# A change to a kernel

A Trainium2 kernel in raw Bass. Each change is traced through the code before it is run; then its result is given, and at the end why.

## The inputs

From the reference program:

~~~python
kernel_name = 'mk_gps_d1_gnn_r32_6e814c'
~~~

The reference program's inputs, by name, type and shape:

~~~text
x: float32 [3125, 256]
src: int32 [50000]
dst: int32 [50000]
L0_gnn_W: float32 [8, 256, 256]
L0_gnn_att_src: float32 [8, 256]
L0_gnn_att_dst: float32 [8, 256]
L0_gnn_bias_gat: float32 [8, 256]
L0_gnn_gate_weights: float32 [8]
L0_gnn_ln_gamma: float32 [256]
L0_gnn_ln_beta: float32 [256]
L0_gnn_Wo: float32 [256, 256]
L0_gnn_bo: float32 [256]
L0_mix_w_norm1: float32 [256]
L0_mix_w_qkv: float32 [256, 768]
L0_mix_w_out: float32 [256, 256]
L0_mix_b_out: float32 [256]
L0_mix_w_norm2: float32 [256]
L0_ffn_gate_w: float32 [256, 16]
L0_ffn_gate_b: float32 [16]
L0_ffn_w1: float32 [16, 256, 512]
L0_ffn_b1: float32 [16, 512]
L0_ffn_w2: float32 [16, 512, 256]
L0_ffn_b2: float32 [16, 256]
L0_ffn_gamma: float32 [256]
L0_ffn_beta: float32 [256]
~~~

## The kernel

This version passes the check below. Parts that the changes do not touch are left out, as marked.

~~~python
from contextlib import ExitStack
import concourse.bass as bass
from concourse import mybir
P = 128
N, D, H = 3125, 256, 8
KD = D // P
NT = -(-N // P)
NP = NT * P
LAST = N - (NT - 1) * P
NE = 50000
CHUNKS = -(-NE // P)
DW = P // H
WINDOWS = -(-N // DW)
STEPS = CHUNKS + WINDOWS - 1
G, HG = 16, 8
GROUPS = -(-STEPS // G)
SJ = -(-(GROUPS * G) // P)
SP_ = SJ * P
ONE, AS = D, D + 1
# ... lines 20 to 27 left out
HD = D // QH
E, F, FK = 16, 512, 512 // P
# ... lines 30 to 37 stand in the diff
I32, U32 = mybir.dt.int32, mybir.dt.uint32
ALU = mybir.AluOpType
ACT = mybir.ActivationFunctionType
AX = mybir.AxisListType
ds = bass.ds
class Count:
    def __init__(self, sem, n=1, base=0):
        self.sem, self.n, self.base = sem, n, base
    def at(self, t, k=None):
        return self.base + t * self.n + (self.n if k is None else k)
    def again(self, tiles):
        return Count(self.sem, self.n, self.at(tiles - 1))
    def then(self, tiles, n=1):
        return Count(self.sem, n, self.at(tiles - 1))
def wait(eng, count, t, k=None):
    v = count.at(t, k)
    if not isinstance(v, int) or v > 0:
        eng.wait_ge(count.sem, v)
def pipeline(eng, n, stages, U=2, extra=2, between=None):
    L = max(lag for lag, _ in stages)
    start = L + extra
    turns = (n - start) // U
    for tau in range(start):
        for lag, stage in stages:
            if 0 <= tau - lag < n:
                t = tau - lag
                stage(t, t % U, t // U)
    if between:
        between()
    with eng.Fori(0, turns) as i:
        for u in range(U):
            for lag, stage in stages:
                t = start + u - lag
                stage(i * U + t, t % U, i + t // U)
    for tau in range(start + turns * U, n + L):
        for lag, stage in stages:
            if 0 <= tau - lag < n:
                t = tau - lag
                stage(t, t % U, t // U)
def tile(T, t, lo, hi):
    return T[:, t, lo:hi] if isinstance(t, int) else T[:, ds(t, 1), lo:hi].rearrange("p t f -> p (t f)")
def col(T, t, n=1):
    return T[:, t * n:t * n + n] if isinstance(t, int) else T[:, ds(t * n, n)]
def row(T, t):
    return T[t * P:(t + 1) * P, :] if isinstance(t, int) else T[ds(t * P, P), :]
def at_row(ap):
    return bass.IndirectOffsetOnAxis(ap=ap, axis=0)
class Line:
    def __init__(self, sem):
        self.sem, self.n = sem, 0
    def on(self, eng):
        self.eng = eng
        return self
    def do(self, ins):
        ins.then_inc(self.sem, 1)
        self.n += 1
        self.eng.wait_ge(self.sem, self.n)
class Loads:
    def __init__(self, sem):
        self.sem, self.n = sem, 0
    def expect(self, n):
        self.n += n
    def wait(self, eng, but=0):
        eng.wait_ge(self.sem, 16 * (self.n - but))
def build(nc, a, out):
    with ExitStack() as top:
        def dram(name, shape, dt=F32):
            return nc.dram_tensor(name, shape, dt, kind="Internal").ap()
        def sb(name, shape, dt=F32, ctx=top):
            return ctx.enter_context(nc.sbuf_tensor(name, shape, dt))
        def ps(ctx, name, shape=(P, 512)):
            return ctx.enter_context(nc.psum_tensor(name, list(shape), F32))
        def sem(name):
# ... lines 111 to 120 stand in the diff
        o += 16 + SJ
        tile_win, dst_no = cst[:, o:o + 2 * NT].rearrange("p (j t) -> p j t", t=NT), cst[:, o + 2 * NT:o + 2 * NT + 1]
# ... lines 123 to 125 left out
        from_end, part_row = cst[:, o:o + E], cst[:, o + E:o + 2 * E]
        o += 2 * E
        minus, same_head = cst[:, o:o + P], cst[:, o + P:o + 2 * P]
# ... lines 129 to 141 stand in the diff
        qT = qT_x2.rearrange("p (k n) -> p k n", k=KD)
# ... lines 143 to 153 left out
        consts = Loads(sem("consts_loaded"))
        moves = Loads(sem("sp_moved"))
        s_gate = sem("s_gate")
# ... lines 157 to 166 left out
        with ExitStack() as ctx:
# ... lines 168 to 222 left out
            with nc.Block() as block:
                @block.sync
                def _(sp):
                    sp.dma_start(cst[:, :], a["cst"][:, :]).then_inc(consts.sem, 16)
# ... lines 227 to 236 left out
                    def store(t, c, r):
                        wait(sp, a_sb, t)
                        sp.sem_inc(s_gate, 1)
                        wait(sp, copied, t)
                        sp.sem_inc(s_gate, 1)
                        sp.dma_start(row(node_rows, t), tile(xna, t, 0, RW)).then_inc(moves.sem, 16)
# ... lines 243 to 375 left out
                def _(dve):
                    line = v_chain.on(dve)
                    dve.memset(eps[:, 0:1], LN_EPS)
                    dve.memset(eps[:, 1:2], RMS_EPS)
                    dve.memset(eps[:, 2:3], 0.0)
# ... lines 381 to 387 stand in the diff
                    dve.wait_ge(ends_ps, 2)
                    for j in range(SJ):
                        line.do(dve.tensor_scalar(junk[:, :], pE[:, 0:C1], step_no[:, j:j + 1], None, ALU.is_lt, ALU.add, accum_out=cs[:, 0, j:j + 1]))
# ... lines 391 to 523 left out
            after = sb("after", [P, P], ctx=ctx)
# ... lines 525 to 542 left out
            has = sb("has", [P, SJ, DW], ctx=ctx)
            mm_ = sb("mm", [P, SJ, P], ctx=ctx)
# ... lines 545 to 572 left out
            lm_in, chain_ps, share, rs_ps = qk_sb.then(NT), a_sb.then(NT, 2), Count(sem("share"), 2), kv_done.then(NT)
# ... lines 574 to 937 left out
                    def store(i):
                        def stage(g):
                            k = 2 * g + i
                            for q in range(PARTS):
                                wait(sp, acced, g, i * HG + (q + 1) * HP)
                                sp.dma_start(agg_rows[k * HG + q * HP:k * HG + (q + 1) * HP, :, :].rearrange("s p f -> p s f"),
                                             acc[:, k % VA, q * HP:(q + 1) * HP, 0:D]).then_inc(s_agg[k % VA], 16)
                        return stage
# ... lines 946 to 967 left out
        y_all = sb("y_all", [P, NT, D], ctx=node_ctx)
        al = sb("al", [P, 2, NT, H], ctx=node_ctx)
        with ExitStack() as ctx:
# ... lines 971 to 977 left out
            md_win = dram("md_win", (2 * P * DW, 2 * H))
# ... lines 979 to 989 stand in the diff
            AG = sb("AG", [P, 2, H, D], ctx=ctx)
# ... lines 991 to 994 left out
            gtb = sb("gtb", [P, E], ctx=ctx)
# ... lines 996 to 1007 stand in the diff
            yt = sb("yt", [P, 2, D], ctx=ctx)
            yT = sb("yT", [P, 2, KD, P], ctx=ctx)
            pA = [ps(ctx, f"pa{i}") for i in range(4)]
            pW, pG, pX, pY = ps(ctx, "pW_"), ps(ctx, "pG_"), ps(ctx, "pX_"), ps(ctx, "pY_")
            consts.expect(4 + KD)
            s_AG, s_xo = [sem(f"s_AG{c}") for c in range(2)], [sem(f"s_xo{c}") for c in range(2)]
            lr_in, own_in, agg_in, aT_ps = Count(sem("lr_in")), Count(sem("own_in")), Count(sem("agg_in")), Count(sem("aT_ps"), 4)
            aT_a, aT_v, w_ps = Count(sem("aT_a"), 2), Count(sem("aT_v"), 2), Count(sem("w_ps"))
            nT_ps, nT_sb, g_ps, yT_ps, yT_sb = (Count(sem(n)) for n in ("nT_ps", "nT_sb", "g_ps", "yT_ps", "yT_sb"))
            s_scat = [sem(f"s_scat{c}") for c in range(2)]
            xt = sb("xt", [P, 2, D], ctx=ctx)
# ... lines 1019 to 1025 stand in the diff
            y_sum, y_mom, y_std, y_inv, y_out = y_norm = norm_counts("y")
            def clear(eng, half):
                eng.wait_ge(zero_in, 3)
# ... lines 1029 to 1035 stand in the diff
                    sp.dma_start(wn2[:, :], a["mix_w_norm2"].partition_broadcast(P)).then_inc(consts.sem, 16)
                    sp.wait_ge(s_mdw, 32)
# ... lines 1038 to 1040 left out
                    sp.dma_start(mdg[:, :, :, :], md_win[0:NP, :].rearrange("(t p) (i h) -> p t i h", p=P, h=H)).then_inc(moves.sem, 16)
                    moves.expect(1)
                    for k in range(KD):
                        sp.dma_start(W[:, k, :, :], a["W"][:, k * P:(k + 1) * P, :].rearrange("h p d -> p h d")).then_inc(consts.sem, 16)
# ... lines 1045 to 1071 stand in the diff
                        wait(pool, agg_in, t - 2)
                        pool.sem_inc(s_gate, 1)
                        pool.tensor_copy(lr[:, c:c + 1], col(last_row, t)).then_inc(lr_in.sem, 1)
                        wait(pool, lr_in, t)
                        pool.sem_inc(s_gate, 1)
                        pool.indirect_dma_start(AG[:, c, :, :].rearrange("p h f -> p (h f)"), None,
                                                agg_rows.rearrange("s (d h) f -> (s d) (h f)", h=H), at_row(lr[:, c:c + 1])).then_inc(s_AG[c], 16)
                    def with_bias(t, c, r):
# ... lines 1080 to 1082 left out
                    def with_x(t, c, r):
# ... lines 1084 to 1090 left out
                        pool.sem_inc(s_gate, 1)
                        pool.tensor_tensor(tile(x2, t, 0, D), tile(x2, t, 0, D), hw[:, c, :], ALU.add).then_inc(x_sum.sem, 1)
                        wait(pool, x_sum, t, 3)
                        pool.sem_inc(s_gate, 1)
                        pool.tensor_tensor(tile(x2, t, 0, D), tile(x2, t, 0, D), xt[:, c, :], ALU.add).then_inc(x_sum.sem, 1)
# ... lines 1096 to 1118 stand in the diff
                    act.wait_ge(al_in, 1)
                    act.activation(es[:, 2:4, :, :], es[:, 2:4, :, :], ACT.Exp).then_inc(al_ex, 1)
                    act.wait_ge(al_done, 1)
                    def scaled(t, c, r):
# ... lines 1123 to 1129 left out
                    def own_rows(t, c, r):
# ... lines 1131 to 1141 left out
                    def root(i, counts):
                        def stage(t, c, r):
                            wait(act, counts[1], t)
                            act.activation(st[:, c, i, 7:8], st[:, c, i, 7:8], ACT.Sqrt, bias=eps[:, 0:1]).then_inc(counts[2].sem, 1)
                        return stage
# ... lines 1147 to 1150 left out
                    def copy_y(t, c, r):
# ... lines 1152 to 1154 left out
                    def keep_y(t, c, r):
                        wait(act, y_out, t)
                        act.sem_inc(s_gate, 1)
                        act.activation(tile(y_all, t, 0, D), yt[:, c, :], ACT.Copy).then_inc(y_kept.sem, 1)
                    def move_y(t, c, r):
                        wait(act, y_kept, t)
# ... lines 1161 to 1174 stand in the diff
                    consts.wait(pe)
# ... lines 1176 to 1228 left out
                def _(dve):
                    def neighbours(lo, hi):
                        def stage(t, c, r):
                            if lo == 0:
                                dve.wait_ge(s_AG[c], (r + 1) * 16)
                                wait(dve, own_in, t)
                            for h in range(lo, hi):
                                ins = dve.scalar_tensor_tensor(out=own[:, c, h, :], in0=AG[:, c, h, :], scalar=al[:, 0, t, h:h + 1] if isinstance(t, int) else al[:, 0, ds(t, 1), h:h + 1].rearrange("p t h -> p (t h)"),
                                                               in1=own[:, c, h, :], op0=ALU.mult, op1=ALU.add)
                            if hi == H:
                                ins.then_inc(agg_in.sem, 1)
                        return stage
# ... lines 1241 to 1272 left out
                    def normalise(i, counts):
                        def stage(t, c, r):
                            wait(dve, counts[3], t)
                            if i:
                                wait(dve, yT_ps, t - 2)
                                wait(dve, y_kept, t - 2)
                            dve.tensor_scalar(yt[:, c, :] if i else res[:, c, :], source(i, t, c), st[:, c, i, 6:7], st[:, c, i, 7:8],
                                              ALU.subtract, ALU.mult).then_inc(counts[4].sem, 1)
                        return stage
                    def logits(t, c, r):
                        wait(dve, lg_ps, t)
                        wait(dve, rank_ps, t - 2)
                        dve.tensor_tensor(lgt[:, c, 0, :], pY[:, D:D + E], gtb[:, :], ALU.add).then_inc(lg_in.sem, 1)
                    def top(i):
# ... lines 1287 to 1293 stand in the diff
                                wait(dve, pick_kept, t - 2)
                            wait(dve, picked, t, i)
                            if step == 0:
                                ins = dve.tensor_reduce(value(k), lgt[:, c, k, :], AX.X, ALU.max)
# ... lines 1298 to 1306 stand in the diff
                                wait(dve, rank_ps, t - 1)
                                ins = dve.tensor_tensor(both[:, c, :], one_hot(0), one_hot(1), ALU.add)
                            ins.then_inc(picked.sem, 1)
                        return stage
                    def place(i):
                        def stage(t, c, r):
                            wait(dve, placed, t, i)
                            if i == 0:
                                wait(dve, rank_ps, t)
                                wait(dve, placed, t - 1)
                                ins = dve.tensor_tensor(tk[:, c, 1, :], pY[:, D + E:D + 2 * E], used[:, :], ALU.add)
                            elif i == 1:
                                ins = dve.tensor_tensor(used[:, :], pY[:, D + 2 * E:D + 3 * E], used[:, :], ALU.add)
                            elif i == 2:
                                ins = dve.tensor_tensor(prod2[:, c, :, :], tk[:, c, 1, :].unsqueeze(1).to_broadcast([P, 2, E]),
                                                        pick[:, c, 0:2 * E].rearrange("p (k e) -> p k e", k=2), ALU.mult)
                            elif i == 3:
                                ins = dve.tensor_reduce(pick[:, c, 2 * E:2 * E + 2], prod2[:, c, :, :], AX.X, ALU.add)
                            else:
                                if not isinstance(r, int) or r > 0:
                                    dve.wait_ge(s_scat[c], r * 32)
                                if isinstance(t, int) and t == NT - 1:
                                    ins = dve.scalar_tensor_tensor(out=slot_x[:, c, :], in0=pick[:, c, 2 * E:2 * E + 2], scalar=is_node, in1=spare_row, op0=ALU.mult, op1=ALU.add)
                                else:
# ... lines 1331 to 1336 stand in the diff
                    dve.reciprocal(ms[:, :], ms[:, :]).then_inc(scale_in, 1)
# ... lines 1338 to 1351 left out
                    PICK, L = [(7, top(i)) for i in range(10)], [(8, place(i)) for i in range(5)]
# ... lines 1353 to 1359 stand in the diff
                    dve.sem_inc(free_in, 1)
                    line.do(dve.tensor_tensor(te[:, 0, :], used[:, :], part_row, ALU.subtract))
                    line.do(dve.tensor_scalar(ti[:, :], te[:, 0, :], float(P - 1), None, ALU.add))
                    line.do(dve.tensor_scalar(ti[:, :], ti[:, :], 7, None, ALU.arith_shift_right))
                    line.do(dve.tensor_copy(te[:, 0, :], ti[:, :]))
                    line.do(dve.tensor_tensor_scan(te[:, 1, :], ones[:, 0:E], te[:, 0, :], 0.0, ALU.mult, ALU.add))
# ... lines 1366 to 1381 stand in the diff
        w2 = sb("w2", [P, E, FK, D], ctx=experts_ctx)
# ... lines 1383 to 1386 left out
        def load_weights(eng, e):
            eng.dma_start(w1[:, e, :, :], a["ffn_w1"][e, :, :].rearrange("(k p) f -> p k f", p=P)).then_inc(s_w[e % WS], 16)
            eng.dma_start(w2[:, e, :, :], a["ffn_w2"][e, :, :].rearrange("(k p) f -> p k f", p=P)).then_inc(s_w[e % WS], 16)
# ... lines 1390 to 1414 stand in the diff
                return eng.value_load(expert_of[0:1, j:j + 1] if isinstance(j, int) else expert_of[0:1, ds(j, 1)], min_val=0, max_val=E - 1)
# ... lines 1416 to 1431 stand in the diff
                    load_weights(sp, 0)
                    sp.dma_start(b1[:, :, :], a["ffn_b1"][:, :, :]).then_inc(consts.sem, 16)
# ... lines 1434 to 1446 left out
                    sp.dma_start(gb[:, :], a["ffn_gamma"].partition_broadcast(P)).then_inc(consts.sem, 16)
# ... lines 1448 to 1454 stand in the diff
                    sp.wait_ge(s_out, 16 * NT)
# ... lines 1456 to 1470 stand in the diff
                        e = expert(act, j)
                        wait(act, he_ps, j)
                        wait(act, ye_ps, j - 2)
                        act.sem_inc(s_gate, 1)
                        for f in range(FK):
# ... lines 1476 to 1499 stand in the diff
                        wait(pe, xeT_sb, j)
# ... lines 1501 to 1515 left out
                def _(dve):
# ... lines 1517 to 1520 left out
                    def take_w1(j, c, r):
# ... lines 1522 to 1526 left out
                    def add_b2(j, c, r):
                        if isinstance(j, int) and j == 0:
                            dve.wait_ge(b2_in, b2_from + 16)
                        e = expert(dve, j)
                        wait(dve, ye_ps, j)
# ... lines 1532 to 1591 stand in the diff
    p = np.arange(P)
    same_step = (p[:, None] // DW == np.arange(HG)[None, :]).repeat(H, axis=1)
    same_window = p[:, None] % (P // DW) == p[None, :] // DW
    window_in_tile = (np.arange(2)[None, :, None] * P + p[:, None, None]) // (P // DW) == np.arange(NT)[None, None, :]
    window_in_tile = window_in_tile.reshape(P, 2 * NT)
    parts = [np.eye(P), p[:, None] < p[None, :], np.ones((P, P)), same_window, np.tile(np.arange(16), (P, 1)),
# ... lines 1598 to 1605 stand in the diff
    g = {k: np.asarray(v) for k, v in inputs.items()}
    x = np.zeros((NP, D), g["x"].dtype)
# ... lines 1608 to 1621 left out
    a["tile_no"] = np.arange(TILES, dtype=np.float32).reshape(1, -1)
# ... lines 1623 to 1635 left out
~~~

## The check

Each version is built for the chip and then run in the instruction-level simulator with its race detector on. The run must end, and the outputs must be finite and agree with the reference within bounds. A version can fail by a data race, a semaphore race, a deadlock, NaN or inf, wrong values, a read of memory that it has not written, or a refusal by the build. The simulator fills memory that was never written with NaN and refuses most reads of bytes that still belong to an earlier tile.

## Change 1, to the kernel above

~~~diff
--- before.py
+++ after.py
@@ -30,8 +30,8 @@
 TILES = (2 * N + E * (P - 1)) // P
 SLOTS = TILES * P
 PART = NP + P
-REC = 2 * E + 5
-XW = D + 4
+REC = 2 * E + 4
+XW = D + 5
 SPARE = E * PART
 LN_EPS, RMS_EPS, ATT_EPS = 1e-5, 1e-6, 1e-6
 F32 = mybir.dt.float32
@@ -111,10 +111,10 @@
             return top.enter_context(nc.semaphore(name))
         node_rows = dram("node_rows", (NP, RW))
         ad_rows = dram("ad_rows", (NP, H))
-        v_rows = dram("v_rows", (NP + P, D))
-        xs_rows = dram("xs_rows", (SPARE + 3 * P, XW))
+        g_rows = dram("g_rows", (2 * NP + 2 * E * P, D))
+        xs_rows = dram("xs_rows", (SPARE + (E + 2) * P, XW))
         agg_rows = dram("agg_rows", (GROUPS * G, P, D))
-        cst = sb("cst", [P, 4 * P + 16 + SJ + 2 * NT + 1 + HG * H + 2 * E + 2 * P + G + 4 + NT + 1])
+        cst = sb("cst", [P, 4 * P + 16 + SJ + 2 * NT + 1 + HG * H + 2 * E + 2 * P + G + 4 + 2 * NT + 2 * E])
         ident, tri, ones, same_win = (cst[:, i * P:(i + 1) * P] for i in range(4))
         o = 4 * P
         iota16, step_no = cst[:, o:o + 16], cst[:, o + 16:o + 16 + SJ]
@@ -129,13 +129,11 @@
         o += 2 * P
         own_step, slot_code = cst[:, o:o + G], cst[:, o + G:o + G + 1]
         is_node, spare_row = cst[:, o + G + 1:o + G + 2], cst[:, o + G + 2:o + G + 4]
-        tok_no = cst[:, o + G + 4:o + G + 5 + NT]
+        place_no, fill_no = cst[:, o + G + 4:o + G + 4 + 2 * NT], cst[:, o + G + 4 + 2 * NT:o + G + 4 + 2 * NT + 2 * E]
         eps = sb("eps", [P, 3])
         last_row = sb("last_row", [P, NT], U32)
         last_step = sb("last_step", [P, 2], U32)
-        tok = sb("tok", [P, NT + 1], U32)
         used = sb("used", [P, E])
-        e_code = sb("e_code", [P, TILES])
         expert_of = sb("expert_of", [1, TILES], I32)
         row_of = sb("row_of", [1, TILES], I32)
         qT_x2 = sb("qT_x2", [P, NT * D])
@@ -381,7 +379,6 @@
                     line.do(dve.memset(vv[:, :, :, P:P + 1], 1.0))
                     consts.wait(dve)
                     line.do(dve.tensor_scalar(end_i[:, :], end_i[:, :], 4, None, ALU.arith_shift_right))
-                    line.do(dve.tensor_copy(tok[:, :], tok_no))
                     line.do(dve.tensor_scalar(ends[:, 0, :], end_i[:, :], -1.0, float(WINDOWS - 1), ALU.mult, ALU.add))
                     dve.tensor_tensor(ends[:, 1, :], ends[:, 0, :], ends[:, 2, :], ALU.add).then_inc(end_ready, 1)
                     line.do(dve.tensor_scalar(cs[:, 5, :], step_no, -1.0, None, ALU.add))
@@ -979,11 +976,12 @@
             s_mdw, al_in, al_ex, al_done, scale_in = sem("s_mdw"), sem("al_in"), sem("al_ex"), sem("al_done"), sem("scale_in")
             lr = sb("lr", [P, 2], U32, ctx)
             ti = sb("ti", [P, E], I32, ctx)
-            tj = sb("tj", [P, 2, TILES, E], ctx=ctx)
-            tv = sb("tv", [P, 4, TILES], ctx=ctx)
-            jn = sb("jn", [P, TILES], ctx=ctx)
+            tj = sb("tj", [1, 2, TILES, E], ctx=ctx)
+            tv = sb("tv", [1, 4, TILES], ctx=ctx)
+            jn = sb("jn", [1, TILES], ctx=ctx)
             free_row = sb("free_row", [1, E], I32, ctx)
-            fill_row = sb("fill_row", [P, XW], ctx=ctx)
+            zero = sb("zero", [P, D], ctx=ctx)
+            fill_tail = sb("fill_tail", [P, 2 * E, XW - D], ctx=ctx)
             te = sb("te", [P, 3, E], ctx=ctx)
             free_in, zero_in = sem("free_in"), sem("zero_in")
             cleared = sem("b2_in")
@@ -996,12 +994,12 @@
             xg = sb("xg", [P, 2, D], ctx=ctx)
             lgt = sb("lgt", [P, 2, 2, E], ctx=ctx)
             tk = sb("tk", [P, 2, 2, E], ctx=ctx)
-            last = sb("last_equal", [P, 2], ctx=ctx)
+            last = sb("last_equal", [P, 2, 2], ctx=ctx)
             both = sb("both", [P, 2, E], ctx=ctx)
             pick = sb("pick", [P, 2, REC], ctx=ctx)
             prod2 = sb("prod2", [P, 2, 2, E], ctx=ctx)
             slot_x = sb("slot_x", [P, 2, 2], U32, ctx)
-            ysc = sb("ysc", [P, 2, XW], ctx=ctx)
+            ysc = sb("ysc", [P, 2, 2, XW], ctx=ctx)
             res = sb("res", [P, 2, D], ctx=ctx)
             st = sb("st", [P, 2, 2, 8], ctx=ctx)
             nT = sb("nT", [P, 2, KD, P], ctx=ctx)
@@ -1019,7 +1017,8 @@
             hw_in = Count(sem("hw_in"))
             s_xt, x_sum = [sem(f"s_xt{c}") for c in range(2)], Count(sem("x_sum"), 4)
             picked, rank_ps, placed, pick_kept, y_moved = Count(sem("picked"), 10), Count(sem("rank_ps")), Count(sem("placed"), 5), Count(sem("pick_kept")), Count(sem("y_moved"))
-            lg_ps, lg_in, xg_in, xo_in, y_kept, tok_in = (Count(sem(n)) for n in ("lg_ps", "lg_in", "xg_in", "xo_in", "y_kept", "tok_in"))
+            lg_ps, lg_in, xg_in, xo_in, y_kept = (Count(sem(n)) for n in ("lg_ps", "lg_in", "xg_in", "xo_in", "y_kept"))
+            tail_in = Count(sem("tail_in"))
             def norm_counts(name):
                 return [Count(sem(name + "_sum")), Count(sem(name + "_mom"), 2), Count(sem(name + "_std")), Count(sem(name + "_inv")), Count(sem(name + "_out"))]
             r_sum, r_mom, r_std, r_inv, r_out = r_norm = norm_counts("res")
@@ -1029,7 +1028,8 @@
                 eng.wait_ge(free_in, 1)
                 for e in range(half, E, 3):
                     first = eng.value_load(free_row[0:1, e:e + 1], min_val=0, max_val=E * PART - P)
-                    eng.dma_start(xs_rows[ds(first, P), :], fill_row[:, :]).then_inc(s_scat[0] if half == 2 else cleared, 16)
+                    eng.dma_start(xs_rows[ds(first, P), 0:D], zero[:, :]).then_inc(s_scat[0] if half == 2 else cleared, 16)
+                    eng.dma_start(xs_rows[ds(first, P), D:XW], fill_tail[:, e, :]).then_inc(s_scat[0] if half == 2 else cleared, 16)
             with nc.Block() as block:
                 @block.sync
                 def _(sp):
@@ -1045,27 +1045,25 @@
                     sp.dma_start(betb[:, :], a["ffn_beta"].partition_broadcast(P)).then_inc(consts.sem, 16)
                     sp.dma_start(gtw[:, :, :], a["ffn_gate_w"].rearrange("(k p) n -> p k n", p=P)).then_inc(consts.sem, 16)
                     sp.dma_start(gtb[:, :], a["ffn_gate_b"].partition_broadcast(P)).then_inc(consts.sem, 16)
-                    sp.dma_start(jn[:, :], a["tile_no"][0, :].partition_broadcast(P)).then_inc(consts.sem, 16)
-                    def store(t, c, r):
-                        wait(sp, y_kept, t)
-                        sp.dma_start(row(v_rows, t), tile(y_all, t, 0, D)).then_inc(s_xo[c], 16)
+                    sp.dma_start(jn[:, :], a["tile_no"][:, :]).then_inc(consts.sem, 16)
                     def load_x(t, c, r):
                         wait(sp, x_sum, t - 2)
                         sp.dma_start(xt[:, c, :], row(a["x"], t)).then_inc(s_xt[c], 16)
                     for c in range(NT // HX):
                         sp.dma_start(x2[:, c * HX:(c + 1) * HX, :], mix_rows[c * HX * P:(c + 1) * HX * P, :].rearrange("(t p) f -> p t f", p=P)).then_inc(s_hx[min(c, 1)], 16)
-                    pipeline(sp, NT, [(0, load_x), (7, store)])
+                    pipeline(sp, NT, [(0, load_x)])
                     clear(sp, 0)
-                    sp.dma_start(xs_rows[SPARE:SPARE + P, :], fill_row[:, :]).then_inc(cleared, 16)
-                    sp.dma_start(v_rows[NP:NP + P, :], fill_row[:, 0:D]).then_inc(cleared, 16)
-                    for c in range(2):
-                        sp.wait_ge(s_xo[c], 16 * len(range(c, NT, 2)))
-                    sp.wait_ge(cleared, 16 * (E - len(range(2, E, 3)) + 2))
+                    spare = xs_rows[SPARE:SPARE + E * P, :].rearrange("(i p) f -> p i f", p=P)
+                    sp.dma_start(spare[:, :, 0:D], zero[:, :].unsqueeze(1).to_broadcast([P, E, D])).then_inc(cleared, 16)
+                    sp.dma_start(spare[:, :, D:XW], fill_tail[:, E:2 * E, :]).then_inc(cleared, 16)
+                    sp.wait_ge(cleared, 32 * (E - len(range(2, E, 3)) + 1))
                 @block.gpsimd
                 def _(pool):
-                    pool.memset(fill_row[:, 0:D], 0.0).then_inc(zero_in, 1)
-                    pool.memset(fill_row[:, D + 1:XW], 0.0).then_inc(zero_in, 1)
-                    pool.tensor_copy(fill_row[:, D:D + 1].bitcast(U32), tok[:, NT:NT + 1]).then_inc(zero_in, 1)
+                    pool.memset(zero[:, :], 0.0).then_inc(zero_in, 1)
+                    pool.memset(fill_tail[:, :, 1:XW - D], 0.0).then_inc(zero_in, 1)
+                    pool.tensor_copy(fill_tail[:, :, 0].bitcast(U32), fill_no).then_inc(zero_in, 1)
+                    pool.memset(ysc[:, :, 0, D + 1:D + 2], 1.0)
+                    pool.memset(ysc[:, :, 1, D + 1:D + 2], 0.0)
                     for j in range(2):
                         pool.indirect_dma_start(mdw[:, j, :], None, md_rows.rearrange("(s d) m -> s (d m)", d=DW), at_row(last_step[:, j:j + 1])).then_inc(s_mdw, 16)
                     def gather(t, c, r):
@@ -1096,23 +1094,18 @@
                     def with_beta(t, c, r):
                         wait(pool, y_out, t)
                         pool.tensor_tensor(tile(x2, t, 0, D), tile(x2, t, 0, D), betb[:, :], ALU.add).then_inc(xo_in.sem, 1)
-                    def with_token(t, c, r):
-                        if not isinstance(r, int) or r > 0:
-                            pool.wait_ge(s_scat[c], r * 32)
-                        pool.sem_inc(s_gate, 1)
-                        pool.tensor_copy(ysc[:, c, D:D + 1].bitcast(U32), col(tok, t)).then_inc(tok_in.sem, 1)
                     def scatter(t, c, r):
                         wait(pool, placed, t)
                         wait(pool, y_moved, t)
+                        wait(pool, tail_in, t)
                         wait(pool, pick_kept, t)
-                        wait(pool, tok_in, t)
                         pool.sem_inc(s_gate, 1)
                         for k in range(2):
-                            pool.indirect_dma_start(xs_rows[:, :], at_row(slot_x[:, c, k:k + 1]), ysc[:, c, :], None).then_inc(s_scat[c], 16)
-                    pipeline(pool, NT, [(0, gather), (2, with_x), (3, with_bias), (6, with_beta), (7, with_token), (8, scatter)])
+                            pool.indirect_dma_start(xs_rows[:, :], at_row(slot_x[:, c, k:k + 1]), ysc[:, c, k, :], None).then_inc(s_scat[c], 16)
+                    pipeline(pool, NT, [(0, gather), (2, with_x), (3, with_bias), (6, with_beta), (9, scatter)])
                     clear(pool, 2)
                     for c in range(2):
-                        pool.wait_ge(s_scat[c], 32 * len(range(c, NT, 2)) + (1 - c) * 16 * len(range(2, E, 3)))
+                        pool.wait_ge(s_scat[c], 32 * len(range(c, NT, 2)) + (1 - c) * 32 * len(range(2, E, 3)))
                 @block.scalar
                 def _(act):
                     act.activation(ms[:, :], ms[:, :], ACT.Sqrt, bias=eps[:, 1:2]).then_inc(rms_in, 1)
@@ -1161,14 +1154,17 @@
                         if not isinstance(r, int) or r > 0:
                             act.wait_ge(s_scat[c], r * 32)
                         act.sem_inc(s_gate, 1)
-                        act.activation(ysc[:, c, 0:D], tile(y_all, t, 0, D), ACT.Copy).then_inc(y_moved.sem, 1)
-                    def keep_pick(t, c, r):
+                        for k in range(2):
+                            ins = act.activation(ysc[:, c, k, 0:D], tile(y_all, t, 0, D), ACT.Copy)
+                        ins.then_inc(y_moved.sem, 1)
+                    def keep_values(t, c, r):
                         wait(act, picked, t)
                         if not isinstance(r, int) or r > 0:
                             act.wait_ge(s_scat[c], r * 32)
                         act.sem_inc(s_gate, 1)
-                        act.activation(ysc[:, c, D + 1:XW], pick[:, c, 2 * E + 2:REC], ACT.Copy).then_inc(pick_kept.sem, 1)
-                    pipeline(act, NT, [(8, keep_pick), (4, root(0, r_norm)), (5, root(1, y_norm)), (2, copy_a), (4, copy_n), (5, keep_y), (5, copy_y), (2, scaled), (0, own_rows), (7, move_y)])
+                        act.activation(ysc[:, c, :, D + 2:D + 4], pick[:, c, 2 * E + 2:REC].unsqueeze(1).to_broadcast([P, 2, 2]), ACT.Copy)
+                        act.activation(ysc[:, c, :, D + 4], pick[:, c, 2 * E + 2:2 * E + 3].to_broadcast([P, 2]), ACT.Copy, scale=-1.0).then_inc(pick_kept.sem, 1)
+                    pipeline(act, NT, [(8, keep_values), (4, root(0, r_norm)), (5, root(1, y_norm)), (2, copy_a), (4, copy_n), (5, keep_y), (5, copy_y), (2, scaled), (0, own_rows), (8, move_y)])
                     clear(act, 1)
                 @block.tensor
                 def _(pe):
@@ -1287,7 +1283,6 @@
                         def stage(t, c, r):
                             one_hot = lambda k: pick[:, c, k * E:(k + 1) * E]
                             value = lambda k: pick[:, c, 2 * E + 2 + k:2 * E + 3 + k]
-                            last_of = lambda k: last[:, c:c + 1] if k else pick[:, c, REC - 1:REC]
                             k, step = divmod(i, 5)
                             if i == 0:
                                 wait(dve, lg_in, t)
@@ -1298,9 +1293,9 @@
                             elif step == 1:
                                 ins = dve.scalar_tensor_tensor(out=tk[:, c, 0, :], in0=lgt[:, c, k, :], scalar=value(k), in1=from_end, op0=ALU.is_equal, op1=ALU.mult)
                             elif step == 2:
-                                ins = dve.tensor_reduce(last_of(k), tk[:, c, 0, :], AX.X, ALU.max)
+                                ins = dve.tensor_reduce(last[:, c, k:k + 1], tk[:, c, 0, :], AX.X, ALU.max)
                             elif step == 3:
-                                ins = dve.tensor_scalar(one_hot(k), from_end, last_of(k), None, ALU.is_equal)
+                                ins = dve.tensor_scalar(one_hot(k), from_end, last[:, c, k:k + 1], None, ALU.is_equal)
                             elif k == 0:
                                 ins = dve.scalar_tensor_tensor(out=lgt[:, c, 1, :], in0=one_hot(0), scalar=-3e38, in1=lgt[:, c, 0, :], op0=ALU.mult, op1=ALU.add)
                             else:
@@ -1331,6 +1326,10 @@
                                     ins = dve.tensor_scalar(slot_x[:, c, :], pick[:, c, 2 * E:2 * E + 2], 0.0, None, ALU.add)
                             ins.then_inc(placed.sem, 1)
                         return stage
+                    def own_place(t, c, r):
+                        if not isinstance(r, int) or r > 0:
+                            dve.wait_ge(s_scat[c], r * 32)
+                        dve.tensor_scalar(ysc[:, c, :, D].bitcast(U32), col(place_no, t, 2), 0.0, None, ALU.add).then_inc(tail_in.sem, 1)
                     line = v_chain.on(dve)
                     line.do(dve.tensor_copy(used[:, :], part_row))
                     dve.wait_ge(rms_in, 1)
@@ -1353,7 +1352,7 @@
                     pipeline(dve, NT, [(4, residual), (5, node_out), (4, stats(0, r_norm)), (6, logits), L[0], (5, stats(1, y_norm)), L[1], PICK[0],
                                        (4, moments(0, r_norm)), L[2], (5, moments(1, y_norm)), PICK[1], (1, neighbours(0, 1)), PICK[2], (1, neighbours(1, 2)), L[3],
                                        (4, inverse(0, r_norm)), PICK[3], (5, inverse(1, y_norm)), (1, neighbours(2, 3)), (4, normalise(0, r_norm)), PICK[4],
-                                       (5, normalise(1, y_norm)), L[4], (2, copy_a), PICK[5], (1, neighbours(3, 4)), PICK[6], (1, neighbours(4, 5)), PICK[7],
+                                       (5, normalise(1, y_norm)), L[4], (2, copy_a), (8, own_place), PICK[5], (1, neighbours(3, 4)), PICK[6], (1, neighbours(4, 5)), PICK[7],
                                        (1, neighbours(5, 6)), PICK[8], (1, neighbours(6, 7)), PICK[9], (1, neighbours(7, H))])
                     wait(dve, placed, NT - 1)
                     line.do(dve.tensor_copy(free_row[:, :], used[0:1, :]))
@@ -1366,16 +1365,14 @@
                     line.do(dve.tensor_tensor(te[:, 2, :], te[:, 1, :], te[:, 0, :], ALU.subtract))
                     line.do(dve.tensor_scalar(te[:, 2, :], te[:, 2, :], float(P), None, ALU.mult))
                     line.do(dve.tensor_tensor(te[:, 2, :], te[:, 2, :], part_row, ALU.subtract))
-                    line.do(dve.tensor_tensor(tj[:, 0, :, :], te[:, 1, :].unsqueeze(1).to_broadcast([P, TILES, E]), jn[:, :].unsqueeze(2).to_broadcast([P, TILES, E]), ALU.is_le))
-                    line.do(dve.tensor_tensor(tj[:, 1, :, :], tj[:, 0, :, :], te[:, 0, :].unsqueeze(1).to_broadcast([P, TILES, E]), ALU.mult))
+                    line.do(dve.tensor_tensor(tj[:, 0, :, :], te[0:1, 1, :].unsqueeze(1).to_broadcast([1, TILES, E]), jn[:, :].unsqueeze(2).to_broadcast([1, TILES, E]), ALU.is_le))
+                    line.do(dve.tensor_tensor(tj[:, 1, :, :], tj[:, 0, :, :], te[0:1, 0, :].unsqueeze(1).to_broadcast([1, TILES, E]), ALU.mult))
                     line.do(dve.tensor_reduce(tv[:, 0:2, :], tj[:, :, :, :], AX.X, ALU.add))
-                    line.do(dve.tensor_scalar(expert_of[:, :], tv[0:1, 0, :], float(E - 1), None, ALU.min))
+                    line.do(dve.tensor_scalar(expert_of[:, :], tv[:, 0, :], float(E - 1), None, ALU.min))
                     line.do(dve.tensor_tensor(tv[:, 1, :], jn[:, :], tv[:, 1, :], ALU.subtract))
-                    line.do(dve.tensor_scalar(tv[:, 2, :], tv[:, 0, :], float(E), float(P), ALU.is_lt, ALU.mult))
-                    line.do(dve.tensor_tensor(tv[:, 1, :], tv[:, 1, :], tv[:, 2, :], ALU.mult))
+                    line.do(dve.tensor_scalar(tv[:, 1, :], tv[:, 1, :], float(P), None, ALU.mult))
                     line.do(dve.tensor_scalar(tv[:, 3, :], tv[:, 0, :], float(PART), None, ALU.mult))
-                    line.do(dve.tensor_tensor(row_of[:, :], tv[0:1, 1, :], tv[0:1, 3, :], ALU.add))
-                    line.do(dve.tensor_scalar(e_code[:, :], tv[:, 0, :], -1.0, float(E), ALU.mult, ALU.add))
+                    line.do(dve.tensor_tensor(row_of[:, :], tv[:, 1, :], tv[:, 3, :], ALU.add))
         node_ctx.close()
         experts_ctx = ExitStack()
         w1 = sb("w1", [P, E, KD, F], ctx=experts_ctx)
@@ -1390,25 +1387,24 @@
         with ExitStack() as ctx:
             U = 6
             S3 = 3
-            TS = 6
-            xe = sb("xe", [P, S3, XW], ctx=ctx)
+            XS = 6
+            xe = sb("xe", [P, XS, XW], ctx=ctx)
             xeT = sb("xeT", [P, 2, KD, P], ctx=ctx)
             w1e = sb("w1e", [P, S3, KD, F], ctx=ctx)
             hT = sb("hT", [P, 2, FK, P], ctx=ctx)
             ye = sb("ye", [P, 2, D], ctx=ctx)
             yw = sb("yw", [P, 2, D], ctx=ctx)
-            tail = sb("tail", [P, TS, XW - D], ctx=ctx)
-            wt = sb("wt", [P, TS, 4], ctx=ctx)
+            wt = sb("wt", [P, XS, 4], ctx=ctx)
             pX = [ps(ctx, f"pXe{c}") for c in range(2)]
             pH = [ps(ctx, f"pHe{c}") for c in range(2)]
             pY = [ps(ctx, f"pYe{c}") for c in range(2)]
-            s_xe = [sem(f"s_xe{c}") for c in range(S3)]
+            s_xe = [sem(f"s_xe{c}") for c in range(XS)]
             s_ye = [sem(f"s_ye{c}") for c in range(2)]
             w_ready = sem("w_ready")
             xeT_ps, xeT_sb = xT_ps.again(NT), xT_sb.again(NT)
             w1_in, he_ps = Count(sem("w1_in")), Count(sem("he_ps"))
             he_sb, ye_ps, ye_sb = (Count(sem(n)) for n in ("he_sb", "ye_ps", "ye_sb"))
-            tail_in, share_ex, wt_in, yw_in = lg_in.again(NT), r_std.again(NT), picked.then(NT, 4), r_inv.again(NT)
+            own_y, yw_in, share_ex, wt_in = xg_in.again(NT), r_inv.again(NT), r_std.again(NT), picked.then(NT, 2)
             def nth(c, r, slots):
                 return r * (U // slots) + c // slots
             def expert(eng, j):
@@ -1416,16 +1412,16 @@
             def of_expert(T, e, k):
                 return T[:, ds(e, 1), k, :].rearrange("p e n -> p (e n)")
             VG = 5
-            v = w1[:, :, :, :].rearrange("p e k f -> p (e k f)")[:, 0:NT * D].rearrange("p (t f) -> p t f", f=D)
+            g = w1[:, :, :, :].rearrange("p e k f -> p (e k f)")[:, 0:NT * 2 * D].rearrange("p (t k f) -> p t k f", k=2, f=D)
             o = w2[:, :, :, :].rearrange("p e k f -> p (e k f)")[:, 0:NT * D].rearrange("p (t f) -> p t f", f=D)
             sf = sb("sf", [P, NT, 8], ctx=ctx)
             gb = sb("gb", [P, D], ctx=ctx)
             s_v = [sem(f"s_v{i}") for i in range(NT // VG)]
             consts.expect(2)
             b2_in = s_xo[0]
-            b2_from = 16 * len(range(0, NT, 2))
+            b2_from = 0
             s_out = sem("s_out")
-            v_sum, v_mom, v_sd, v_inv, o_half, o_in = (c.again(NT) for c in (r_sum, y_sum, y_std, y_inv, r_out, y_out))
+            v_in, v_sum, v_mom, v_sd, v_inv, o_half, o_in = (c.again(NT) for c in (lg_in, r_sum, y_sum, y_std, y_inv, r_out, y_out))
             with nc.Block() as block:
                 @block.sync
                 def _(sp):
@@ -1448,7 +1444,8 @@
                     for c in range(2):
                         sp.wait_ge(s_ye[c], 16 * (TILES // 2))
                     for t in range(NT):
-                        sp.dma_start(v[:, t, :], row(v_rows, t)).then_inc(s_v[t // VG], 16)
+                        m = LAST if t == NT - 1 else P
+                        sp.dma_start(g[0:m, t, :, :], g_rows[0:2 * NP, :].rearrange("(k t p) f -> t p k f", k=2, p=P)[t, 0:m, :, :]).then_inc(s_v[t // VG], 16)
                     for t in range(NT):
                         wait(sp, o_in, t)
                         sp.dma_start(row(out, t), o[:, t, :]).then_inc(s_out, 16)
@@ -1456,15 +1453,17 @@
                 @block.scalar
                 def _(act):
                     def load(j, c, r):
-                        wait(act, xeT_ps, j - S3)
-                        wait(act, tail_in, j - S3)
-                        first = act.value_load(row_of[0:1, j:j + 1] if isinstance(j, int) else row_of[0:1, ds(j, 1)], min_val=0, max_val=SPARE)
-                        act.dma_start(xe[:, c % S3, :], xs_rows[ds(first, P), :]).then_inc(s_xe[c % S3], 16)
+                        wait(act, xeT_ps, j - XS)
+                        if not isinstance(j, int) or j >= XS:
+                            act.wait_ge(s_ye[c % 2], nth(c, r, 2) * 16 - 32)
+                        act.sem_inc(s_gate, 1)
+                        first = act.value_load(row_of[0:1, j:j + 1] if isinstance(j, int) else row_of[0:1, ds(j, 1)], min_val=0, max_val=SPARE + E * P - P)
+                        act.dma_start(xe[:, c, :], xs_rows[ds(first, P), :]).then_inc(s_xe[c], 16)
                     def second_share(j, c, r):
-                        wait(act, tail_in, j)
-                        wait(act, wt_in, j - TS)
+                        act.wait_ge(s_xe[c], (nth(c, r, XS) + 1) * 16)
+                        wait(act, yw_in, j - XS)
                         act.sem_inc(s_gate, 1)
-                        act.activation(wt[:, c, 0:1], tail[:, c, 1:2], ACT.Exp, scale=-1.0, bias=tail[:, c, 2:3]).then_inc(share_ex.sem, 1)
+                        act.activation(wt[:, c, 0:2], xe[:, c, D + 2:D + 4], ACT.Exp, bias=xe[:, c, D + 4:XW], accum_out=wt[:, c, 2:3]).then_inc(share_ex.sem, 1)
                     def relu(j, c, r):
                         if isinstance(j, int) and j == 0:
                             consts.wait(act, 1)
@@ -1476,24 +1475,17 @@
                             ins = act.activation(hT[:, c % 2, f, :], pH[c % 2][:, f * P:(f + 1) * P], ACT.Relu,
                                                  bias=b1[:, ds(e, 1), f:f + 1].rearrange("p e f -> p (e f)"))
                         ins.then_inc(he_sb.sem, 1)
-                    def weighted(j, c, r):
-                        wait(act, ye_sb, j)
-                        wait(act, wt_in, j)
-                        if not isinstance(j, int) or j >= 2:
-                            act.wait_ge(s_ye[c % 2], nth(c, r, 2) * 16)
-                        act.sem_inc(s_gate, 1)
-                        act.activation(yw[:, c % 2, :], ye[:, c % 2, :], ACT.Copy, scale=wt[:, c, 3:4]).then_inc(yw_in.sem, 1)
-                    pipeline(act, TILES, [(0, load), (2, second_share), (2, relu), (3, weighted)], U, S3)
-                    for g in range(NT // VG):
-                        wait(act, v_mom, (g + 1) * VG - 1)
-                        act.activation(sf[:, g * VG:(g + 1) * VG, 7], sf[:, g * VG:(g + 1) * VG, 7], ACT.Sqrt, bias=eps[:, 0:1]).then_inc(v_sd.sem, 1)
+                    pipeline(act, TILES, [(0, load), (2, relu), (1, second_share)], U, S3)
+                    for i in range(NT // VG):
+                        wait(act, v_mom, (i + 1) * VG - 1)
+                        act.activation(sf[:, i * VG:(i + 1) * VG, 7], sf[:, i * VG:(i + 1) * VG, 7], ACT.Sqrt, bias=eps[:, 0:1]).then_inc(v_sd.sem, 1)
                 @block.tensor
                 def _(pe):
                     def turn(j, c, r):
-                        pe.wait_ge(s_xe[c % S3], (nth(c, r, S3) + 1) * 16)
+                        pe.wait_ge(s_xe[c], (nth(c, r, XS) + 1) * 16)
                         wait(pe, xeT_sb, j - 2)
                         for k in range(KD):
-                            mm = pe.transpose(pX[c % 2][:, k * P:(k + 1) * P], xe[:, c % S3, k * P:(k + 1) * P], ident)
+                            mm = pe.transpose(pX[c % 2][:, k * P:(k + 1) * P], xe[:, c, k * P:(k + 1) * P], ident)
                         mm.then_inc(xeT_ps.sem, 1)
                     def hidden(j, c, r):
                         wait(pe, w1_in, j)
@@ -1532,60 +1524,58 @@
                         wait(dve, yw_in, j - 2)
                         dve.sem_inc(s_gate, 1)
                         dve.tensor_tensor(ye[:, c % 2, :], pY[c % 2][:, 0:D], b2[:, ds(e, 1), :].rearrange("p e n -> p (e n)"), ALU.add).then_inc(ye_sb.sem, 1)
-                    def share_sum(j, c, r):
+                    def share_inverse(j, c, r):
                         wait(dve, share_ex, j)
-                        dve.tensor_scalar(wt[:, c, 1:2], wt[:, c, 0:1], 1.0, None, ALU.add).then_inc(wt_in.sem, 1)
-                    def own_share(j, c, r):
-                        code = e_code[:, j:j + 1] if isinstance(j, int) else e_code[:, ds(j, 1)]
-                        dve.scalar_tensor_tensor(out=wt[:, c, 2:3], in0=tail[:, c, 3:4], scalar=code, in1=wt[:, c, 0:1], op0=ALU.is_equal, op1=ALU.max).then_inc(wt_in.sem, 1)
-                    def share_inverse(j, c, r):
+                        dve.reciprocal(wt[:, c, 2:3], wt[:, c, 2:3]).then_inc(wt_in.sem, 1)
+                    def share(j, c, r):
                         wait(dve, wt_in, j, 1)
                         dve.sem_inc(s_gate, 1)
-                        dve.reciprocal(wt[:, c, 1:2], wt[:, c, 1:2]).then_inc(wt_in.sem, 1)
-                    def weight(j, c, r):
-                        wait(dve, wt_in, j, 3)
+                        dve.scalar_tensor_tensor(out=wt[:, c, 3:4], in0=wt[:, c, 1:2], scalar=xe[:, c, D + 1:D + 2], in1=wt[:, c, 2:3], op0=ALU.max, op1=ALU.mult).then_inc(wt_in.sem, 1)
+                    def weighted(j, c, r):
+                        wait(dve, ye_sb, j)
+                        wait(dve, own_y, j)
+                        wait(dve, wt_in, j)
+                        if not isinstance(j, int) or j >= 2:
+                            dve.wait_ge(s_ye[c % 2], nth(c, r, 2) * 16)
                         dve.sem_inc(s_gate, 1)
-                        dve.tensor_tensor(wt[:, c, 3:4], wt[:, c, 1:2], wt[:, c, 2:3], ALU.mult).then_inc(wt_in.sem, 1)
-                    pipeline(dve, TILES, [(2, share_sum), (2, own_share), (1, copy_x), (2, share_inverse), (0, take_w1), (2, weight), (3, add_b2)], U, S3)
+                        dve.scalar_tensor_tensor(out=yw[:, c % 2, :], in0=ye[:, c % 2, :], scalar=wt[:, c, 3:4], in1=xe[:, c, 0:D], op0=ALU.mult, op1=ALU.add).then_inc(yw_in.sem, 1)
+                    pipeline(dve, TILES, [(1, share_inverse), (1, copy_x), (1, share), (3, add_b2), (0, take_w1), (3, weighted)], U, S3)
                     consts.wait(dve)
                     wait(dve, xo_in, NT - 1)
-                    for g in range(NT // VG + 1):
-                        if g < NT // VG:
-                            dve.wait_ge(s_v[g], 16 * VG)
-                            for t in range(g * VG, (g + 1) * VG):
-                                dve.bn_stats(sf[:, t, 0:6], v[:, t, :]).then_inc(v_sum.sem, 1)
-                        if g:
-                            wait(dve, v_sd, g - 1)
-                            s = slice((g - 1) * VG, g * VG)
+                    for i in range(NT // VG + 1):
+                        if i < NT // VG:
+                            for t in range(i * VG, (i + 1) * VG):
+                                wait(dve, v_in, t)
+                                dve.bn_stats(sf[:, t, 0:6], g[:, t, 0, :]).then_inc(v_sum.sem, 1)
+                        if i:
+                            s = slice((i - 1) * VG, i * VG)
+                            wait(dve, v_sd, i - 1)
                             dve.reciprocal(sf[:, s, 7], sf[:, s, 7]).then_inc(v_inv.sem, 1)
                             for t in range(s.start, s.stop):
-                                wait(dve, v_mom, t)
-                                dve.scalar_tensor_tensor(out=o[:, t, :], in0=v[:, t, :], scalar=sf[:, t, 6:7], in1=gb[:, :], op0=ALU.subtract, op1=ALU.mult).then_inc(o_half.sem, 1)
-                        if g < NT // VG:
-                            for t in range(g * VG, (g + 1) * VG):
+                                dve.scalar_tensor_tensor(out=o[:, t, :], in0=g[:, t, 0, :], scalar=sf[:, t, 6:7], in1=gb[:, :], op0=ALU.subtract, op1=ALU.mult).then_inc(o_half.sem, 1)
+                        if i < NT // VG:
+                            for t in range(i * VG, (i + 1) * VG):
                                 wait(dve, v_sum, t)
                                 dve.bn_aggr(sf[:, t, 6:8], sf[:, t, 0:6]).then_inc(v_mom.sem, 1)
-                        if g:
-                            wait(dve, v_inv, g - 1)
+                        if i:
+                            wait(dve, v_inv, i - 1)
                             for t in range(s.start, s.stop):
                                 wait(dve, o_half, t)
                                 dve.scalar_tensor_tensor(out=o[:, t, :], in0=o[:, t, :], scalar=sf[:, t, 7:8], in1=tile(x2, t, 0, D), op0=ALU.mult, op1=ALU.add).then_inc(o_in.sem, 1)
                 @block.gpsimd
                 def _(pool):
-                    def keep_tail(j, c, r):
-                        pool.wait_ge(s_xe[c % S3], (nth(c, r, S3) + 1) * 16)
-                        wait(pool, wt_in, j - TS)
+                    def with_own(j, c, r):
+                        wait(pool, xeT_ps, j)
                         pool.sem_inc(s_gate, 1)
-                        pool.tensor_copy(tail[:, c, :].bitcast(U32), xe[:, c % S3, D:XW].bitcast(U32)).then_inc(tail_in.sem, 1)
-                    def add_to_token(j, c, r):
-                        if not isinstance(j, int) or j > 0:
-                            pool.wait_ge(s_ye[(c + 1) % 2], nth(c + 1, r, 2) * 16)
+                        pool.tensor_scalar(xe[:, c, 0:D], xe[:, c, 0:D], xe[:, c, D + 1:D + 2], None, ALU.mult).then_inc(own_y.sem, 1)
+                    def to_token(j, c, r):
                         wait(pool, yw_in, j)
                         pool.sem_inc(s_gate, 1)
-                        pool.indirect_dma_start(v_rows[:, :], at_row(tail[:, c, 0:1].bitcast(U32)), yw[:, c % 2, :], None, compute_op=ALU.add).then_inc(s_ye[c % 2], 16)
-                    pipeline(pool, TILES, [(1, keep_tail), (3, add_to_token)], U, S3)
-                    for c in range(2):
-                        pool.wait_ge(s_ye[c], 16 * (TILES // 2))
+                        pool.indirect_dma_start(g_rows[:, :], at_row(xe[:, c, D:D + 1].bitcast(U32)), yw[:, c % 2, :], None).then_inc(s_ye[c % 2], 16)
+                    pipeline(pool, TILES, [(1, with_own), (3, to_token)], U, S3)
+                    for t in range(NT):
+                        pool.wait_ge(s_v[t // VG], 16 * VG)
+                        pool.tensor_tensor(g[:, t, 0, :], g[:, t, 0, :], g[:, t, 1, :], ALU.add).then_inc(v_in.sem, 1)
         experts_ctx.close()
 def constants():
     import numpy as np
@@ -1598,8 +1588,8 @@
              p[:, None] + P * np.arange(SJ)[None, :], window_in_tile, (p % DW)[:, None], same_step,
              np.tile(E - np.arange(E), (P, 1)), np.tile(PART * np.arange(E), (P, 1)),
              -np.eye(P), p[:, None] % H == p[None, :] % H, p[:, None] // H == np.arange(G)[None, :], (p // H + 1 + 2 * DW)[:, None],
-             (p < LAST)[:, None], np.where(p[:, None] < LAST, 0, SPARE + P + p[:, None] + P * np.arange(2)[None, :]),
-             p[:, None] + P * np.arange(NT + 1)[None, :]]
+             (p < LAST)[:, None], np.where(p[:, None] < LAST, 0, SPARE + E * P + p[:, None] + P * np.arange(2)[None, :]),
+             (p[:, None, None] + P * np.arange(NT)[None, :, None] + NP * np.arange(2)[None, None, :]).reshape(P, 2 * NT), 2 * NP + p[:, None] + P * np.arange(2 * E)[None, :]]
     return np.concatenate([np.asarray(x, np.float32) for x in parts], axis=1)
 def lay_out(inputs):
     import numpy as np
~~~

### Trace

1. The hunks in order.
- REC goes 37 to 36 and XW 260 to 261.
- `v_rows` gives way to `g_rows` (10496 rows), `xs_rows` grows to SPARE+18·128 rows, and `cst` gains `place_no` and `fill_no`. `tok` and `e_code` go.
- `tj`, `tv`, `jn` shrink to one partition. `fill_row` becomes `zero` and `fill_tail`, and `last` and `ysc` gain a k axis.
- `tok_in` becomes `tail_in`. `clear` issues two DMAs per expert.
- SP loses `store` and fills E spare tiles. Pool presets the flags and scatters at lag 9. ACT writes values for both k, with `move_y` at lag 8. DVE gains `own_place`.
- The tile table drops its clamp to one spare tile.
- Expert block: six `xe` slots, no `tail`, ACT Exp with an accumulator, DVE `share` and `weighted`, Pool `with_own` and a plain scatter. At the end the two halves of `g` are added.

2. Sizes. NT=25, NP=3200, LAST=53, TILES=8282//128=64, PART=3328, SPARE=53248. `place_no` ends at 3199+3200=6399. `fill_no` runs from 6400 to 6400+127+31·128=10495, the last row of `g_rows`. Pad slots run from SPARE+2048 to SPARE+2303, inside SPARE+2304. The `cst` tail is G+4+50+32, in the order of `parts`. `place_no` is laid out (t, k), and `col(place_no, t, 2)` takes exactly that pair.

3. Is every column of a scattered row written? `move_y` writes 0:D, `own_place` D, the Pool memsets D+1, and `keep_values` D+2:D+4 and D+4. These are disjoint, and XW=D+5 closes the row. Scatter waits for `y_moved`, `tail_in` and `pick_kept`. The flag memsets carry no increment. They precede `pool.tensor_copy(lr...)`, whose `lr_in` Pool waits for. Each Q7 core takes instructions in order and an instruction completes only when all eight cores are done, as the Trainium skill's GPSIMD page describes. That wait therefore covers the memsets, which touch each core's own partitions.

4. Reuse of `ysc[:, c]`. For t=2, r=1, the writers `own_place`, `keep_values` and `move_y` wait for `s_scat[0]` ≥ 32, both scatters of t=0. For t=24, r=12, they wait for 384, which is tiles 0 to 22. The clear DMAs join `s_scat[0]` only after scatter(24) is issued, and that needs those writers, so they cannot satisfy the wait early. The total is 13·32+5·32=576, and the closing wait asks 416+160.

5. Could lag 9 deadlock? DVE at turn t+8 waits in `own_place(t)` for scatter(t-2), Pool's turn t+7. That scatter needs DVE and ACT work of turn t+6. Pool's earlier stages in its turn, `gather(t+7)` and `with_beta(t+1)`, need `agg_in(t+5)` and `y_out(t+1)`, both DVE turn t+6. ACT at t+8 also needs Pool at t+7 at the latest. The turn numbers fall round the loop. Parts of `with_x` and `with_bias` are left out, but their lags are unchanged.

6. Clears. `cleared` receives (6+5)·2 DMAs plus two spare fills, 24·16=384; SP waits 32·(11+1)=384. All wait for `zero_in` ≥ 3, met by two memsets and the copy of `fill_no`. An expert's hole is at most 127 rows above its count, inside PART. The spare view is [P,E,·], and its two sources have shapes [P,E,D] and [P,E,5].

7. Tile table. Does row_of exceed the spare area? For j past the used tiles, tv0=16 and row = 53248+(j-used)·128. At least ceil(6250/128)=49 tiles are used, so j-used ≤ 14, below E. The value_load bound is SPARE+15·128. The broadcasts from `te[0:1, ...]` and `jn` are [1,TILES,E], matching `tj`. Every table step goes through `line.do`.

8. Weights. Exp with bias -v1 gives 1 and exp(v2-v1), and the accumulator their sum. `share` takes max(exp(v2-v1), flag) times the inverse: the first share for flag 1, the second for flag 0. `with_own` multiplies y by the flag, so y enters once. Filler tails are zero past column D, giving finite values.

9. Slot reuse in `xe`. `load(6)` waits for `xeT_ps` of tile 0 and `s_ye[0]` ≥ 3·16-32=16, tile 0's completed scatter. `load(63)`: c=3, r=10, nth=31, wait 464, so 29 odd tiles, the last being 57=63-6. Could a later scatter supply part of that count, as the Trainium skill's DMA page warns for shared semaphores? `weighted(j)` waits for `s_ye[c % 2]` ≥ nth·16 before `yw_in(j)`, so one scatter per parity is in flight. Completion of tile j-6 implies `yw_in`, hence `own_y`, `wt_in`, `share_ex` and `xeT_ps`: every reader of the slot is done.

10. Accesses within a tile. `with_own` overwrites xe 0:D only after `wait(pool, xeT_ps, j)`, so the transposes have finished. ACT reads D+2 up and DVE reads D+1, neither rewritten. `weighted` waits for `own_y`. `wt` slot j is rewritten after `yw_in(j-6)`. `wt_in` counts two per tile: `share` waits for the first, `weighted` for both.

11. Cycle in the expert block? At turn j+1 DVE starts with `share_inverse(j)`, which needs ACT's `second_share(j)`, issued after `relu(j-1)`. That needs PE's hidden product of j-1, fed by `copy_x(j-1)` at DVE turn j and `take_w1(j-1)` at turn j-1. ACT's `load(j+1)` needs the scatter of j-5, Pool turn j-2. The PE pipeline's lag line is left out; the printed dependencies fall.

12. The counters. `v_in` takes `lg_in.again` in place of the old tail count, `own_y` takes `xg_in.again`, and `wt_in` is `picked.then(NT, 2)` with base 250. The increments of `xg_in` are left out. `b2_from` becomes 0, consistent with the removed `store`, the only printed incrementer of `s_xo[0]`.

13. Final sum. SP waits 16·32 on both `s_ye` before overwriting w1; this implies all hidden products and `take_w1`. `g` needs 25·512=12800 floats of 16384. The t=24 load fills 53 partitions. Are the other 75 unwritten? They lie in `w1` expert 12 (12288 up), loaded as finite weights. The waits of `take_w1` are left out. Pool waits 80 on `s_v` before the add, DVE waits for `v_in`, and the dropped `v_mom` wait is covered by `v_sd`. Only real rows of `g_rows` are read, and all have been scattered.

14. Space in the expert block, bytes per partition: w1 and w2 131072, `qT_x2` 25600, `cst` 1038·4=4152, w1e 12288, hT 4096, xeT 2048, xe 6264, ye and yw 4096, sf, gb and wt 1920, small top tensors about 700. That is 192236. With b2 and b1 as their indexing suggests, 16640 more: about 208876 against about 212800. The margin is near 4 KiB, and the net growth about 2.9 KiB. Some allocations are left out, so the total stays open.

15. Operand rules. The strided `.bitcast(U32)` keeps four-byte elements; Pool touches only SBUF; scalar pointers are [P,1].

16. No fault follows from the printed lines. The riskiest new access is `load` overwriting `xe[:, c]` while Pool's scatter may still read its offsets; `act.wait_ge(s_ye[c % 2], nth(c, r, 2) * 16 - 32)` closes it, kept sound by the wait in `weighted`. A refusal for space is the main remaining risk. The forecast is a pass.

Verdict before the run: it passes the check (chance of passing: 75 in 100).

### Result

The version passed the check. It also gave the right result on a Trainium2 chip.

## Why change 1 passed

A near version produced NaN or inf:

~~~text
NonfiniteError: g_rows has 38400 nan elements, 58.59375%
~~~

From that version to this one:

~~~diff
--- before.py
+++ after.py
@@ -1445,5 +1445,6 @@
                         sp.wait_ge(s_ye[c], 16 * (TILES // 2))
                     for t in range(NT):
-                        sp.dma_start(g[:, t, :, :], g_rows[0:2 * NP, :].rearrange("(k t p) f -> t p k f", k=2, p=P)[t, :, :, :]).then_inc(s_v[t // VG], 16)
+                        m = LAST if t == NT - 1 else P
+                        sp.dma_start(g[0:m, t, :, :], g_rows[0:2 * NP, :].rearrange("(k t p) f -> t p k f", k=2, p=P)[t, 0:m, :, :]).then_inc(s_v[t // VG], 16)
                     for t in range(NT):
                         wait(sp, o_in, t)
~~~

The easiest place to break was the last node tile in the final loads. `g_rows` is internal DRAM, written only by `to_token`. The two halves start at rows 0 and NP=3200, and their real tokens fill rows 0 to 3124 and 3200 to 6324. Filler rows go to 6400 and up through `fill_no`, and rows of no token go to pad slots that `row_of` never reaches. Rows 3125 to 3199 and 6325 to 6399 are therefore never written.

The near version loads `[t, :, :, :]`. At t=24 that takes 128 rows of each half, 128·2·256=65536 elements. Of these 75·2·256=38400 were never written, which is 58.59375%, exactly the message's count and share. The simulator fills unwritten memory with NaN, so that read is refused.

`m = LAST if t == NT - 1 else P` cuts the last load to 53 rows per half, all scattered. Partitions 53 to 127 of `g[:, 24, :, :]` keep the finite weights of `w1` expert 12, since 24·512=12288=12·1024, so Pool's add and `bn_stats` meet no NaN there.

The deciding rule is the checker's fill of unwritten memory, with the row counts from the code. The near version on a chip: not run.

The trace in hindsight. The forecast was right. Step 13 decided it: it asked about the 75 partitions beyond the 53 loaded, found finite `w1` weights there, and noted that only scattered rows of `g_rows` are read.

Step 2 is false in "Pad slots run from SPARE+2048": `np.where` gives 0 below partition 53, so the first is SPARE+2048+53=SPARE+2101; the end, SPARE+2303, is right.

Step 14 left the space total open; the build settles it. Steps 5, 11, 12 and 13 leaned on left-out lines, namely parts of `with_x` and `with_bias`, the PE pipeline, the increments of `xg_in` and the waits of `take_w1`. The pass shows no deadlock or miscount there in the simulator, and the chip run gave the right result.

To carry over. When row-scattered writes replace a full-tile store to a DRAM buffer, list which rows are ever written and check that the later tiled load of a ragged last tile reads only those, and that the partitions it skips hold finite data.
